# A change to a kernel

A Trainium2 kernel in raw Bass. Each change is traced through the code before it is run; then its result is given, and at the end why.

## The inputs

The reference program's inputs, by name, type and shape:

~~~text
x: float32 [1250, 512]
src: int32 [20000]
dst: int32 [20000]
L0_gnn_W: float32 [512, 512]
L0_gnn_a: float32 [1024, 1]
L0_gnn_base_w: float32 [512, 512]
L0_gnn_spline_w: float32 [512, 512, 8]
L1_gnn_W: float32 [3, 512, 512]
L1_gnn_b: float32 [3, 512]
L1_gnn_gamma: float32 [3, 512]
L1_gnn_beta: float32 [3, 512]
~~~

## The kernel

This version passes the check below. Parts that the changes do not touch are left out, as marked.

~~~python
from contextlib import ExitStack
import concourse.bass as bass
from concourse import mybir
F32 = mybir.dt.float32
F32R = mybir.dt.float32r
F16 = mybir.dt.float16
BF16 = mybir.dt.bfloat16
I32 = mybir.dt.int32
ALU = mybir.AluOpType
ACT = mybir.ActivationFunctionType
AX = mybir.AxisListType.X
P = 128
# ... lines 13 to 16 left out
NT = -(-N // P)
# ... lines 18 to 53 left out
HALVES = DC // PAIR
TWINS = SPL // 2
TURNS = TWINS * HALVES
# ... lines 57 to 72 left out
COLS = 4
# ... lines 74 to 97 left out
def build(nc, x, xT, src_flat, dst_flat, WT, a_c, wk, gwT, gvec, outT):
    c16_dram = nc.dram_tensor("c16_scratch", (P, NT, NP), F16, kind="Internal").ap()
    dv_dram = nc.dram_tensor("dv_scratch", (NP,), F32, kind="Internal").ap()
    with ExitStack() as ctx:
        def sem(name):
            return ctx.enter_context(nc.semaphore(name))
# ... lines 104 to 193 left out
        st = small("st", [NT, COLS])
        mx = small("mx", [3, NT])
        wss = small("wss", [1])
        bnd = small("bnd", [2])
        near = small("near", [NT])
# ... lines 199 to 217 left out
        gxw = later_small("gxw", [LAYERS - 1, 2])
        gxj = later_small("gxj", [LAYERS - 1, 2, DC])
        yscale = later_small("yscale", [LAYERS])
        yback = later_small("yback", [LAYERS])
        ywork = later_small("ywork", [2])
        ywi = later_small("ywi", [2], I32)
        dvl = later_small("dvl", [LAYERS, NT])
        rsd = later_small("rsd", [NT])
        assert y5[0] <= used["later"][1], y5[0]
        dT = at("dT", dvb_at, [KS, P], I32)
        sT = at("sT", dvb_at + KS * P, [KS, P], I32)
        junk = at("junk", Z4 + 11400, [8], F32)
        LOW = at("LOW", dvb_at, [NP], F32)
        kwin = at("kwin", Z4 + 2560, [STRIPS, FAN], F16)
        rwin = at("rwin", Z4 + 3200, [STRIPS, FAN], F16)
        Sel = at("Sel", Z4 + 3840, [KS, STRIPS], F16)
        dF = at("dF", Z4 + 4640, [KS], F32)
        sI = at("sI", Z4 + 4648, [STRIPS], I32)
        kall = at("kall", Z4 + 3840, [CHUNKS], F32)
        rall = at("rall", Z4 + 4000, [CHUNKS, FAN], F16)
        kcur = at("kcur", Z4 + 4320, [CHUNKS, FAN], F16)
        bank = ctx.enter_context(nc.psum_tensor("bank", [P, 8, 512], F32))
        bank16 = bank[:, :, :].rearrange("p b c -> p (b c)").bitcast(F16).rearrange("p (b c) -> p b c", b=8)
        pads_set = sem("pads_set")
        consts_set = sem("consts_set")
        consts2_set = sem("consts2_set")
        dst_in = sem("dst_in")
        src_in = sem("src_in")
        x_first = sem("x_first")
        x_in = sem("x_in")
        att_in = sem("att_in")
        wk_even = sem("wk_even")
        wk_odd = sem("wk_odd")
        xT_in = sem("xT_in")
        gw_in = sem("gw_in")
        gpar_in = sem("gpar_in")
        firsts_in = sem("firsts_in")
        firsts_done = sem("firsts_done")
        d16_set = sem("d16_set")
        s16_set = sem("s16_set")
        strips_first = sem("strips_first")
        split_done = sem("split_done")
        x_stats = sem("x_stats")
        picks_set = sem("picks_set")
        keys_done = sem("keys_done")
        rows_done = sem("rows_done")
        kwin_set = sem("kwin_set")
        rwin_set = sem("rwin_set")
        rises_set = sem("rises_set")
        rises_done = sem("rises_done")
        ctl_set = sem("ctl_set")
        onehots = sem("onehots")
        g_onehots = sem("g_onehots")
        g_onehots_used = sem("g_onehots_used")
        g_keys = sem("g_keys")
        g_kcur = sem("g_kcur")
        g_copied = sem("g_copied")
        g_counted = sem("g_counted")
        sub_counted = sem("sub_counted")
        sub_copied = sem("sub_copied")
        a_in = sem("a_in")
        wa_done = sem("wa_done")
# ... lines 280 to 285 stand in the diff
        h_turned = sem("h_turned")
        h_cols = sem("h_cols")
        strow_done = sem("strow_done")
        strow_set = sem("strow_set")
        st_done = sem("st_done")
        st_set = sem("st_set")
        sq_done = sem("sq_done")
        sq_read = sem("sq_read")
        hi_in = [sem(f"hi_in{q}") for q in range(2 * SLOTS)]
        lo_in = [sem(f"lo_in{q}") for q in range(2 * SLOTS)]
        rows_copied = sem("rows_copied")
        bent = sem("bent")
        exp_bias = sem("exp_bias")
        att_set = sem("att_set")
        inv_set = sem("inv_set")
        deg_read = sem("deg_read")
        dv_out = sem("dv_out")
        degs_done = sem("degs_done")
        degs_out = sem("degs_out")
        ln_rowstd = sem("ln_rowstd")
        dvb_set = sem("dvb_set")
        dvc_set = sem("dvc_set")
        ln_inv = sem("ln_inv")
        ln_added = sem("ln_added")
        ln_sqadded = sem("ln_sqadded")
        ln_std = sem("ln_std")
        bn_var = sem("bn_var")
        bn_std = sem("bn_std")
        ln_rows = sem("ln_rows")
        h_rows = sem("h_rows")
        h_high = sem("h_high")
        h_low = sem("h_low")
        masked = sem("masked")
        counts_final = sem("counts_final")
        exps = sem("exps")
        att_high = sem("att_high")
        att_low = sem("att_low")
        agg_unit = sem("agg_unit")
        agg_out = sem("agg_out")
        xpad_set = sem("xpad_set")
        sumsq_set = sem("sumsq_set")
        sumsq_done = sem("sumsq_done")
        wscale_set = sem("wscale_set")
        wk_high = sem("wk_high")
        wk_low = sem("wk_low")
        c16_out = sem("c16_out")
        c16_in = sem("c16_in")
        k_far = sem("k_far")
        k_near = sem("k_near")
        k_clip = sem("k_clip")
        k_sq = sem("k_sq")
        k_cube = sem("k_cube")
        k_mask = sem("k_mask")
        k_upper = sem("k_upper")
        k_lower = sem("k_lower")
        k_val = sem("k_val")
        k_silu = sem("k_silu")
        k_high = sem("k_high")
        k_low = sem("k_low")
        k_used = sem("k_used")
        kan_copied = sem("kan_copied")
        ln_sum = sem("ln_sum")
# ... lines 348 to 403 left out
        def twin(n):
            return n // TURNS, TWINS - 1 - n % TURNS // HALVES, n % HALVES
# ... lines 406 to 411 left out
        def silu_item(g, h):
            return g * HALVES + h + (2 * TURNS if g == NG - 1 else 0)
        def turn_item(n):
            return 2 * HALVES + n + (HALVES if n >= 2 * TURNS else 0)
        def silu_unit(g, h):
            return g * HALVES + h + (4 * TURNS if g == NG - 1 else 0)
        def turn_unit(n):
            return 2 * HALVES + 2 * n + (HALVES if n >= 2 * TURNS else 0)
# ... lines 420 to 423 left out
        def _(sp):
# ... lines 425 to 442 left out
            def turn_high(s):
                sp.wait_ge(att_high, s + 1)
                sp.dma_start(turned(s, 0), HL[:, s % 2, 0, :], transpose=True).then_inc(hi_in[place(s)[0]], 16)
            def turn_low(s):
                sp.wait_ge(att_low, s + 1)
                sp.dma_start(turned(s, 1), HL[:, s % 2, 1, :], transpose=True).then_inc(lo_in[place(s)[0]], 16)
            turn_high(0)
            turn_high(1)
            turn_low(0)
            turn_low(1)
            for s in range(1, NT):
                if s // 2 >= SLOTS:
                    sp.wait_ge(agg_unit, pair_done(s // 2 - SLOTS))
                if s > 1:
                    turn_high(s)
                    turn_low(s)
# ... lines 459 to 481 left out
        def _(pool):
# ... lines 483 to 514 left out
            for t in range(NT):
                d = C16[:, t, t * P:(t + 1) * P]
                nc.gpsimd.tensor_tensor(d, d, ident16[:, :], ALU.add).then_inc(cf_set, 1)
# ... lines 518 to 521 left out
        def _(act):
# ... lines 523 to 556 left out
                act.wait_ge(ln_rows, 1 if t < FIRST_TILES else 2)
                nc.scalar.activation(hx[:, t, :], hx[:, t, :], ACT.Relu, bias=lnr[:, 1, t:t + 1],
                                     scale=lnr[:, 0, t:t + 1]).then_inc(h_rows, 1)
            def turned(t):
                act.wait_ge(h_turned, t + 1)
                if t >= 2:
                    act.wait_ge(strow_done, t - 1)
                nc.scalar.copy(hT[:, t % 2, :, :], bank[:, 3, :]).then_inc(h_cols, 1)
            def dots(t):
                act.wait_ge(strow_done, t + 1)
                if t >= 2:
                    act.wait_ge(st_done, t - 1)
                nc.scalar.copy(strow[0:COLS, t % 2, :], bank[0:COLS, 2, ROW_AT:ROW_AT + P]).then_inc(strow_set, 1)
            def columns_out():
                act.wait_ge(st_done, NT)
                nc.scalar.copy(st[:, :, :].rearrange("p t k -> p (t k)"), bank[:, 2, ST_AT:ST_AT + NT * COLS]
                               ).then_inc(st_set, 1)
            def vectors():
                act.wait_ge(wa_done, 1)
                both = bank[:, 2, WA_AT:WA_AT + 2 * DC].rearrange("p (c k) -> p c k", k=2)
                nc.scalar.copy(wcol[:, :, 0:2], both)
                nc.scalar.mul(wcol[:, :, 2:3], both[:, :, 0:1], BEND)
                nc.scalar.mul(wcol[:, :, 3:4], both[:, :, 0:1], -BEND).then_inc(wa_set, 1)
                act.wait_ge(wa_set, 1)
                nc.scalar.activation(wjunk[:, :], wcol[:, :, 1:2].rearrange("p c k -> p (c k)"), ACT.Square,
                                     accum_out=wsum[:, 0:1]).then_inc(wa_squared, 1)
            def vector_bound():
                act.wait_ge(wa_norm, 1)
                nc.scalar.activation(bnd[:, 0:1], bank[:, 2, NORM_AT:NORM_AT + 1], ACT.Sqrt, bias=tiny[:, 0:1],
                                     scale=BOUND * D).then_inc(bound_in, 1)
            def rows_low(b):
                c0, c1 = b * 512, min((b + 1) * 512, NP)
                act.wait_ge(st_done, c1 // P)
                act.wait_ge(rises_set, 1)
                act.wait_ge(bound_in, 1)
                nc.scalar.activation(SHIFTED[:, c0:c1], trow[:, c0:c1], ACT.Identity, bias=bnd[:, 0:1])
                nc.scalar.mul(LOW[:, c0:c1], trow[:, c0:c1], LEAK).then_inc(rows_copied, 1)
            rows_fanned(0)
            statistics(3)
            rows_fanned(1)
            for n in range(GROUPS):
                copy_group(n)
                if n in S_STATS:
                    statistics(S_STATS[n])
                if n == VECTORS_OUT:
                    vectors()
                if n == BOUND_AT:
                    vector_bound()
                if n == ROOTS_A:
                    roots(0, *V_DONE[2], FIRST_TILES)
                if n == ROOTS_B:
                    roots(1, *V_DONE[7], NT)
                    nc.scalar.activation(mv[:, 0, 0:1], tiny[:, 0:1], ACT.Exp)
                for t in range(NT):
                    if n == TURN_AT[t]:
                        turned(t)
                for t in range(NT):
                    if n == TURN_AT[t] + 1:
                        dots(t)
                for t in range(NT):
                    if n == TURN_AT[t] - 1:
                        activations(t)
# ... lines 619 to 626 stand in the diff
                nc.scalar.activation(ex(s), ex(s), ACT.Exp, bias=bex[:, s:s + 1]).then_inc(exps, 1)
            def weight_high(s):
                act.wait_ge(inv_set, s + 1)
                if s >= 2:
                    q, full = place(s - 2)
                    act.wait_ge(hi_in[q], full)
                nc.scalar.mul(HL[:, s % 2, 0, :], ex(s), rden[:, s:s + 1]).then_inc(att_high, 1)
            def aggregated(i, k0, k1):
                t0 = GROUP_TILES[i][0] * P
                for k in range(k0, k1):
                    act.wait_ge(agg_unit, DC * i + k + 1)
                    nc.scalar.mul(AGG[:, k, t0:t0 + width_of(i)], sums_of(i, k), 1.0 / WEIGHT_SCALE).then_inc(agg_out, 1)
            def weights_high(u):
                act.wait_ge(wscale_set, 1)
                if u >= 2:
                    act.wait_ge(wk_low, u - 1)
                nc.scalar.mul(weights(u)[:, 0, :], raw_weights(u), wsc[:, 0:1]).then_inc(wk_high, 1)
            def mask(s):
                act.wait_ge(counts_final, 1)
                act.wait_ge(mask_set, s)
                if s >= ERING:
                    act.wait_ge(att_low, s - ERING + 1)
                nc.scalar.activation(mask_of(s), C16[:, s, :], ACT.Sign).then_inc(mask_set, 1)
            exponential(0)
            exponential(1)
            weight_high(0)
            for s in range(1, NT):
                weight_high(s)
                if s == 1:
                    mask(2)
                if s + 2 < NT:
                    mask(s + 2)
                if s + 1 < NT:
                    exponential(s + 1)
                if s - 1 in OUT_AFTER:
                    aggregated(OUT_AFTER[s - 1], 2, DC)
                if s in OUT_AFTER:
                    aggregated(OUT_AFTER[s], 0, 2)
                if s in WEIGHTS_AT:
                    weights_high(WEIGHTS_AT[s])
            nc.scalar.activation(mv[:, 1, 0:1], tiny[:, 0:1], ACT.Silu)
            def agg_half(g, h):
                return AGG[:, PAIR * h:PAIR * h + PAIR, g * G:(g + 1) * G]
            def as_half(ap):
                return ap.rearrange("p (c n) -> p c n", c=PAIR)
            def middle(n):
                g, j, h = twin(n)
                if n >= 3:
                    act.wait_ge(k_cube, n - 2)
                nc.scalar.activation(as_half(kr[:, n % 3, :]), agg_half(g, h), ACT.Abs, bias=cen[:, j:j + 1],
                                     scale=INV_STEP).then_inc(k_far, 1)
            def nearest(n):
                act.wait_ge(k_far, n + 1)
                nc.scalar.activation(kr[:, n % 3, :], kr[:, n % 3, :], ACT.Abs, bias=cen[:, 4:5]).then_inc(k_near, 1)
            def clipped(n):
                act.wait_ge(k_near, n + 1)
                if n >= 2:
                    act.wait_ge(k_cube, n - 1)
                nc.scalar.activation(ka[:, n % 2, :], kr[:, n % 3, :], ACT.Relu, bias=cen[:, 5:6], scale=-1.0)
                nc.scalar.activation(kr[:, n % 3, :], kr[:, n % 3, :], ACT.Relu, bias=cen[:, 6:7], scale=-1.0
                                     ).then_inc(k_clip, 1)
            def scratch_free(i):
# ... lines 689 to 696 left out
                nc.scalar.activation(kb[:, n % 2, :], kr[:, n % 3, :], ACT.Square, scale=(4.0 / 6.0) ** 0.5
                                     ).then_inc(k_sq, 1)
            def silu_of(g, h):
                act.wait_ge(agg_out, DC * AGG_NEEDED[g])
                scratch_free(silu_item(g, h))
                nc.scalar.activation(as_half(ks(silu_item(g, h))[:, :]), agg_half(g, h), ACT.Silu).then_inc(k_silu, 1)
            def silu_high(g, h):
                act.wait_ge(k_silu, g * HALVES + h + 1)
                act.wait_ge(k_used, silu_unit(g, h) + 1)
                nc.scalar.copy(BHL[:, silu_unit(g, h) % RING, 0, :, :], as_half(ks(silu_item(g, h))[:, :])
                               ).then_inc(k_high, 1)
            def turn_high(n):
                act.wait_ge(k_val, n + 1)
                if n >= 2:
                    act.wait_ge(k_lower, n - 1)
                nc.scalar.copy(kh[n % 2][:, 0, :], ks(turn_item(n))[:, :]).then_inc(k_high, 1)
            act.wait_ge(c16_out, 16 * NT)
            silu_of(0, 0)
            act.wait_ge(att_low, NT)
            silu_of(0, 1)
            silu_high(0, 0)
            silu_high(0, 1)
            aggregated(3, 0, DC)
            weights_high(2)
            weights_high(3)
            silu_of(1, 0)
            silu_of(1, 1)
            silu_high(1, 0)
            silu_high(1, 1)
            weights_high(4)
            weights_high(5)
            for s in (NT - 2, NT - 1):
                q, full = place(s)
                act.wait_ge(hi_in[q], full)
                act.wait_ge(lo_in[q], full)
            middle(0)
            nearest(0)
            clipped(0)
            squares_of(0, turn_item(0))
            aggregated(4, 0, DC)
            weights_high(6)
            weights_high(7)
            turn_high(0)
            middle(1)
            nearest(1)
            clipped(1)
            middle(2)
            nearest(2)
            for u in range(LATE, 2 * KB):
                if LATE_TURN[u - LATE] == 0:
                    weights_high(u)
            for n in range(1, NG * TURNS):
                i = turn_item(n)
                if n == 2 * TURNS:
                    silu_of(2, 0)
                    turn_high(n - 1)
                    silu_of(2, 1)
                    silu_high(2, 0)
                squares_of(n, i)
                if n + 1 < NG * TURNS:
                    clipped(n + 1)
                if n + 2 < NG * TURNS:
# ... lines 759 to 766 stand in the diff
                    if LATE_TURN[u - LATE] == n:
                        weights_high(u)
            turn_high(NG * TURNS - 1)
            def gw_squared(l, out):
                act.wait_ge(gw_in, 16 * (l + 1))
                nc.scalar.activation(out[:, :], GWf[:, :, :].rearrange("p c o -> p (c o)"), ACT.Square,
                                     accum_out=gsx[:, l, 0:1]).then_inc(gw_squares, 1)
            def width(g):
                return min((g + 1) * G, N) - g * G
            def high_part(g):
                act.wait_ge(ln_dev, g + 1)
                y = slice(g * G, g * G + width(g))
                nc.scalar.activation(XH[:, :, y], AGG[:, :, y], ACT.Relu).then_inc(x_high, 1)
            def squared(g):
                act.wait_ge(ln_dev, g + 1)
                nc.scalar.activation(sqs[g][:, :, :], AGG[:, :, g * G:(g + 1) * G], ACT.Square).then_inc(ln_sqr, 1)
            def deviations(i):
                t = slice(*LN_TILES[i])
                act.wait_ge(ln_var, i + 1)
                nc.scalar.activation(rsd[:, t], bank[:, VAR_BANKS[i], 0:t.stop - t.start], ACT.Sqrt, bias=tiny[:, 1:2],
                                     scale=1.0 / D).then_inc(ln_std, 1)
            def feature_high(l, t):
                act.wait_ge(y_done, l * NT + (t + 1))
                if l == 0:
                    act.wait_ge(ln_inv, 1 if t < LN_TILES[0][1] else 2)
                else:
                    act.wait_ge(gw_scale, l + 1)
                nc.scalar.mul(YH[:, t, :], bank[:, YB + t % YB, :], dvl[:, l, t:t + 1]).then_inc(y_high, 1)
            act.wait_ge(deg_read, 1)
            nc.scalar.activation(dvc[:, :], dvc[:, :], ACT.Sqrt, bias=1.0).then_inc(degs_out, 1)
            act.wait_ge(wk_low, 2 * KB)
            gw_squared(0, GSQ)
            act.wait_ge(k_used, (NG - 1) * UNITS + RING + 2 * HALVES)
            nc.scalar.copy(GWH[:, :, :], GWf[:, :, :]).then_inc(gw_high, 1)
            squared(0)
            squared(1)
            act.wait_ge(k_used, (NG - 1) * UNITS + RING + XH_FREE)
            high_part(0)
            high_part(1)
            deviations(0)
            feature_high(0, 0)
            feature_high(0, 1)
            squared(NG - 1)
            high_part(NG - 1)
            for t in range(2, LN_TILES[0][1]):
                feature_high(0, t)
            deviations(1)
            for t in range(*LN_TILES[1]):
                feature_high(0, t)
            for l in range(LAYERS):
                last = l == LAYERS - 1
                if l > 0:
                    for t in range(NT):
                        feature_high(l, t)
                if not last:
                    act.wait_ge(gw_in, 16 * (l + 2))
                    act.wait_ge(y_done, (l + 1) * NT)
                    nc.scalar.copy(GWH[:, :, :], GWf[:, :, :]).then_inc(gw_high, 1)
                    gw_squared(l + 1, GSQ1)
                for c in range(DC):
                    act.wait_ge(bn_var, l * DC + (c + 1))
# ... lines 828 to 837 left out
        def _(dve):
# ... lines 839 to 869 left out
            def split(i):
# ... lines 871 to 878 left out
                V.scalar_tensor_tensor(kwin[:, k0:k1, :], wide(bank[:, (0, 2)[i], k0:k1], FAN), float(NT),
                                       wide(jI[:, k0:k1], FAN), ALU.mult, ALU.add).then_inc(kwin_set, 1)
# ... lines 881 to 906 left out
            def block_squares():
                dve.wait_ge(sq_done, 1)
                V.tensor_tensor_reduce(out=JSD[:, :], in0=ident[:, :], in1=bank[:, 3, 0:P], scale=1.0, scalar=0.0,
                                       op0=ALU.mult, op1=ALU.add, accum_out=wss[:, 0:1]).then_inc(sq_read, 1)
            def order_check():
# ... lines 912 to 914 left out
                V.tensor_scalar(flat2(jrise[:, :, :]), flat2(drise[:, :, :]), 0.0, None, ALU.is_lt, ALU.add,
                                accum_out=flag[:, 0:1])
                V.tensor_scalar(rises[0:1, :], rises[0:1, :], float(WIN - 1), None, ALU.is_gt, ALU.add,
                                accum_out=flag[0:1, 1:2]).then_inc(rises_set, 1)
            def order_flag():
                dve.wait_ge(rises_done, 1)
                V.tensor_tensor(flag[0:1, 2:3], bank[0:1, 0, 0:1], flag[0:1, 1:2], ALU.add)
# ... lines 922 to 928 left out
            def bounds():
                dve.wait_ge(bound_in, 1)
                V.tensor_scalar(bnd[:, 1:2], bnd[:, 0:1], LEAK, None, ALU.mult).then_inc(bound_set, 1)
# ... lines 932 to 936 left out
                    dve.wait_ge(rwin_set, 1 if n == 0 else 2)
                    dve.wait_ge(kwin_set, 1 if n == 0 else 2)
                stationary(n % BUFS, rwin[:, n * VIS:(n + 1) * VIS, :])
                moving(n % BUFS, kwin[:, n * VIS:(n + 1) * VIS, :], onehots)
                if n == 0:
                    split(1)
                for t in V_STATS.get(n, ()):
                    row_sums(t)
                if n in V_DONE:
                    row_moments(*V_DONE[n])
                if n == ORDER:
                    order_check()
                if n == ORDER_FLAG:
                    order_flag()
                if n == BOUND_AT + 1:
                    bounds()
                if n == SCALES_A:
                    row_scales(0, *V_DONE[2], FIRST_TILES)
                if n == SCALES_B:
                    row_scales(1, *V_DONE[7], NT)
                for t in range(NT):
                    if n == TURN_AT[t] + ROUND_AT:
                        rounded(t)
            dve.wait_ge(ctl_set, 1)
            bad = dve.value_load(ctl[0:1, 0:1], min_val=0, max_val=1 << 20)
            with dve.If(bad > 0):
                dve.wait_ge(sub_copied, GROUPS)
                dve.wait_ge(g_keys, 1)
                V.tensor_copy(sI[:, 0:CHUNKS], bank[:, 6, CHUNKS:2 * CHUNKS])
                dve.drain()
                V.tensor_scalar(rI[:, 0:CHUNKS], sI[:, 0:CHUNKS], P - 1, None, ALU.bitwise_and)
                V.tensor_scalar(jI[:, 0:CHUNKS], sI[:, 0:CHUNKS], 7, None, ALU.arith_shift_right)
                dve.drain()
                V.tensor_copy(rall[:, :, :], wide(rI[:, 0:CHUNKS], FAN))
                V.scalar_tensor_tensor(kall[:, :], bank[:, 6, 0:CHUNKS], float(NT), jI[:, 0:CHUNKS], ALU.mult, ALU.add)
                dve.drain()
                with dve.Fori(0, STEPS) as n:
                    dve.drain()
                    V.tensor_scalar(kcur[:, :, :], wide(kall[:, :], FAN), koff[:, bass.ds(n, 1)], None, ALU.subtract
                                    ).then_inc(g_kcur, 1)
                    with dve.Fori(0, LOTS // 2) as q:
                        for i in range(2):
                            if i == 0:
                                dve.wait_ge(g_kcur, n + 1)
                            dve.wait_ge(g_onehots_used, n * LOTS + q * 2 + (i + 1))
                            for lot in (q * 2 + i,):
                                stationary(i, rall[:, bass.ds(lot * VIS, VIS), :])
                                moving_wide(i, kcur[:, bass.ds(lot * VIS, VIS), :], g_onehots)
                    dve.wait_ge(g_counted, n + 1)
                    V.tensor_copy(C16[:, :, bass.ds(n * SUB, SUB)], bank[:, 4, 0:WIDE].rearrange("p (d j) -> p j d", j=NT)
                                  ).then_inc(g_copied, 1)
                dve.wait_ge(g_copied, 1 + STEPS)
            V.memset(junk[:, 0:1], 0.0).then_inc(counts_final, 1)
            def largest(s):
                if s >= ERING:
                    dve.wait_ge(att_low, s - ERING + 1)
                if s < OWN_MASKS:
                    V.tensor_scalar(mask_of(s), C16[:, s, :], 1.0, None, ALU.min).then_inc(mask_set, 1)
                dve.wait_ge(rows_copied, 3)
                dve.wait_ge(mask_set, s + 1)
                V.tensor_tensor_reduce(out=mask_of(s), in0=mask_of(s), in1=SHIFTED[:, :], scale=1.0, scalar=0.0,
                                       op0=ALU.mult, op1=ALU.max, accum_out=mx[:, 0, s:s + 1]).then_inc(masked, 1)
# ... lines 999 to 1004 stand in the diff
                V.tensor_tensor(bex[:, t], mx[:, 1, t], mx[:, 2, t], ALU.min).then_inc(exp_bias, 1)
            def bent_row(s):
                dve.wait_ge(masked, s + 1)
                V.scalar_tensor_tensor(ex(s), trow, st[:, s, 2:3], LOW[:, :], ALU.add, ALU.max).then_inc(bent, 1)
            def attention(s):
                dve.wait_ge(exps, s + 1)
                V.scalar_tensor_tensor(ex(s), ex(s), 2.0, C16[:, s, :], ALU.min, ALU.mult, accum_out=den[:, s:s + 1]
                                       ).then_inc(att_set, 1)
                dve.wait_ge(att_set, s + 1)
                V.tensor_scalar(den[:, s:s + 1], den[:, s:s + 1], 1e-30, 1.0 / WEIGHT_SCALE, ALU.max, ALU.mult)
                dve.drain()
                V.reciprocal(rden[:, s:s + 1], den[:, s:s + 1]).then_inc(inv_set, 1)
            def attention_low(s):
                dve.wait_ge(att_high, s + 1)
                if s >= 2:
                    q, full = place(s - 2)
                    dve.wait_ge(lo_in[q], full)
                V.scalar_tensor_tensor(HL[:, s % 2, 1, :], ex(s), rden[:, s:s + 1], HL[:, s % 2, 0, :], ALU.mult, ALU.subtract
# ... lines 1023 to 1030 stand in the diff
                dve.drain()
                V.tensor_scalar(wsi[:, 0:1], wsc[:, 1:2].bitcast(I32), 23, None, ALU.arith_shift_right)
                dve.drain()
                V.tensor_scalar(wsi[:, 1:2], wsi[:, 0:1], 125, None, ALU.subtract)
                dve.drain()
                V.tensor_scalar(wsi[:, 0:1], wsi[:, 1:2], 1, None, ALU.arith_shift_right)
                dve.drain()
                V.tensor_scalar(wsi[:, 1:2], wsi[:, 0:1], -1, 141, ALU.mult, ALU.add)
                dve.drain()
                V.tensor_scalar(wsc[:, 0:1].bitcast(I32), wsi[:, 1:2], 23, None, ALU.arith_shift_left).then_inc(wscale_set, 1)
                dve.wait_ge(wscale_set, 1)
                V.reciprocal(wsc[:, 1:2], wsc[:, 0:1])
            def weights_low(m):
                dve.wait_ge(wk_high, m + 1)
                V.scalar_tensor_tensor(weights(m)[:, 1, :], raw_weights(m), wsc[:, 0:1], weights(m)[:, 0, :],
                                       ALU.mult, ALU.subtract).then_inc(wk_low, 1)
            def flat(ap):
                return ap.rearrange("p c n -> p (c n)")
            def cube_outer(n, i):
                dve.wait_ge(k_sq, n + 1)
                V.tensor_tensor(ks(i)[:, :], ka[:, n % 2, :], ks(i)[:, :], ALU.mult)
            def cube_inner(n):
                V.tensor_tensor(kb[:, n % 2, :], kr[:, n % 3, :], kb[:, n % 2, :], ALU.mult).then_inc(k_cube, 1)
            def spline(n, i):
                dve.wait_ge(k_cube, n + 1)
                V.tensor_tensor(ks(i)[:, :], ks(i)[:, :], kb[:, n % 2, :], ALU.subtract).then_inc(k_val, 1)
            def above(n):
                g, j, h = twin(n)
                dve.wait_ge(agg_out, DC * AGG_NEEDED[g])
                V.tensor_scalar(km[:, :].rearrange("p (c n) -> p c n", c=PAIR),
                                AGG[:, PAIR * h:PAIR * h + PAIR, g * G:(g + 1) * G], (j - 1.5) / INV_STEP, None,
                                ALU.is_ge).then_inc(k_mask, 1)
            def silu_low(g, h):
                i = silu_item(g, h)
                dve.wait_ge(k_high, i + 1)
                slot = BHL[:, silu_unit(g, h) % RING, :, :, :]
                V.tensor_tensor(flat(slot[:, 1, :, :]), ks(i)[:, :], flat(slot[:, 0, :, :]), ALU.subtract).then_inc(k_low, 1)
            def turn_low(n):
                i = turn_item(n)
                dve.wait_ge(k_high, i + 1)
                V.tensor_tensor(kh[n % 2][:, 1, :], ks(i)[:, :], kh[n % 2][:, 0, :], ALU.subtract).then_inc(k_low, 1)
            def both(u):
                return BHL[:, u % RING, :, :, :].rearrange("p i c n -> p i (c n)")
            def upper(n):
                u = turn_unit(n)
                dve.wait_ge(k_low, turn_item(n) + 1)
                dve.wait_ge(k_mask, n + 1)
                dve.wait_ge(k_used, u + 1)
                mask = bass.AP(km[:, :].tensor, km[:, :].offset, [km[:, :].ap[0], [0, 2], km[:, :].ap[1]])
                V.tensor_tensor(both(u), kh[n % 2], mask, ALU.mult).then_inc(k_upper, 1)
            def lower(n):
                u = turn_unit(n)
                dve.wait_ge(k_upper, n + 1)
                dve.wait_ge(k_used, u + 2)
                V.tensor_tensor(both(u + 1), kh[n % 2], both(u), ALU.subtract).then_inc(k_lower, 1)
            def copied(g):
                dve.wait_ge(k_used, g * UNITS + (UNITS + RING))
                dve.wait_ge(xT_in, 16)
                dve.wait_ge(xpad_set, 1)
                for c in range(DC):
# ... lines 1091 to 1099 stand in the diff
            attention(1)
            attention_low(0)
            attention_low(1)
            largest(2)
            bent_row(2)
            bias_column(2)
            largest(3)
            for s in range(2, NT):
                attention(s)
                if s + 1 < NT:
                    if s > 2:
                        largest(s + 1)
                    bent_row(s + 1)
                    bias_column(s + 1)
                attention_low(s)
                if s == SQUARES_STEP:
                    block_squares()
                    dve.wait_ge(degs_done, 1)
                    V.tensor_copy(dvc[:, :], bank[:, 3, DEG_AT:DEG_AT + NT]).then_inc(deg_read, 1)
                    dve.wait_ge(sq_read, 1)
                    V.tensor_copy(wsc[:, 0:1], wss[:, 0:1]).then_inc(sumsq_set, 1)
                if s == SCALE_STEP:
                    weight_scale()
            weights_low(0)
            weights_low(1)
            silu_low(0, 0)
            silu_low(0, 1)
            weights_low(2)
            weights_low(3)
            silu_low(1, 0)
            silu_low(1, 1)
            weights_low(4)
            weights_low(5)
            cube_outer(0, turn_item(0))
            cube_inner(0)
            spline(0, turn_item(0))
            dve.wait_ge(agg_unit, DC * len(GROUP_TILES))
            weights_low(6)
            weights_low(7)
            above(0)
            turn_low(0)
            upper(0)
            lower(0)
            for u in range(LATE, 2 * KB):
                if LATE_TURN[u - LATE] == 0:
                    weights_low(u)
            def input_bounds():
                dve.wait_ge(gpar_in, 16)
                V.memset(gsx[:, 0, 1:2], 2.0)
                for l in range(1, LAYERS):
                    for k in range(2):
                        q = gpar[:, 1 + k, l, :]
                        V.tensor_tensor_reduce(out=gxj[:, l - 1, k, :], in0=q, in1=q, scale=1.0, scalar=0.0, op0=ALU.mult,
                                               op1=ALU.add, accum_out=gxw[:, l - 1, k:k + 1])
                dve.drain()
                for l in range(1, LAYERS):
                    ins = V.scalar_tensor_tensor(gsx[:, l, 1:2], gxw[:, l - 1, 0:1], float(NGP), gxw[:, l - 1, 1:2],
                                                 ALU.mult, ALU.add)
# ... lines 1158 to 1164 stand in the diff
                    upper(n - 1)
                    lower(n - 1)
                    silu_low(2, 0)
                if n >= TURNS and n % TURNS == TURNS // 2:
                    copied(n // TURNS - 1)
                if n == TURNS + 2:
                    input_bounds()
                cube_outer(n, i)
# ... lines 1173 to 1179 stand in the diff
                    upper(n - 1)
# ... lines 1181 to 1186 stand in the diff
            above(NG * TURNS - 1)
            turn_low(NG * TURNS - 1)
            upper(NG * TURNS - 1)
            lower(NG * TURNS - 1)
            def chunk_sum(out, src, part, done):
                V.tensor_tensor(out, src[:, 0, :], src[:, 1, :], ALU.add)
                V.tensor_tensor(part[:, :], src[:, 2, :], src[:, 3, :], ALU.add)
                dve.drain()
                V.tensor_tensor(out, out, part[:, :], ALU.add).then_inc(done, 1)
            def added(g):
                chunk_sum(lnxs[g][:, :], XT[:, :, g * G:(g + 1) * G], lnps[g], ln_added)
            def centered(g):
                dve.wait_ge(ln_sum, g + 1)
                for c in range(DC):
                    ins = V.scalar_tensor_tensor(AGG[:, c, g * G:(g + 1) * G], bank[:, MEAN_BANKS[g], 0:G], -1.0 / D,
                                                 XT[:, c, g * G:(g + 1) * G], ALU.mult, ALU.add)
                ins.then_inc(ln_dev, 1)
            def squares_added(g):
                dve.wait_ge(ln_sqr, g + 1)
                dve.drain()
                chunk_sum(LNS[:, g * G:(g + 1) * G], sqs[g], lnps[g], ln_sqadded)
            def split_low(g):
                dve.wait_ge(x_high, g + 1)
                y = slice(g * G, min((g + 1) * G, N))
                V.scalar_tensor_tensor(XL[:, :, y], AGG[:, :, y], 0.0, XH[:, :, y].bitcast(F32), ALU.max, ALU.subtract
                                       ).then_inc(x_low, 1)
            def inverse(i):
                t = slice(*LN_TILES[i])
                dve.wait_ge(ln_std, i + 1)
                V.reciprocal(rsd[:, t], rsd[:, t])
                dve.drain()
                V.tensor_tensor(dvl[:, 0, t], dvl[:, 0, t], rsd[:, t], ALU.mult).then_inc(ln_inv, 1)
            def feature_scale(l):
                dve.wait_ge(gw_sums, l + 1)
                V.tensor_copy(ywork[:, :], bank[:, SUM_BANK[l], 0:2])
                dve.drain()
                V.scalar_tensor_tensor(ywork[:, 0:1], ywork[:, 0:1], 2.0, ywork[:, 1:2], ALU.mult, ALU.mult)
                dve.drain()
                V.tensor_scalar(ywork[:, 1:2], ywork[:, 0:1], 1e-30, None, ALU.add)
                dve.drain()
                V.tensor_scalar(ywi[:, 0:1], ywork[:, 1:2].bitcast(I32), 23, None, ALU.arith_shift_right)
                dve.drain()
                V.tensor_scalar(ywi[:, 1:2], ywi[:, 0:1], 125, None, ALU.subtract)
                dve.drain()
                V.tensor_scalar(ywi[:, 0:1], ywi[:, 1:2], 1, None, ALU.arith_shift_right)
                dve.drain()
                V.tensor_scalar(ywi[:, 1:2], ywi[:, 0:1], -1, 141, ALU.mult, ALU.add)
                dve.drain()
                V.tensor_scalar(yscale[:, l:l + 1].bitcast(I32), ywi[:, 1:2], 23, None, ALU.arith_shift_left)
                dve.drain()
                V.reciprocal(yback[:, l:l + 1], yscale[:, l:l + 1])
                V.tensor_scalar(dvl[:, l, :], dvc[:, :], yscale[:, l:l + 1], None, ALU.mult).then_inc(gw_scale, 1)
            def feature_low(l, t):
                dve.wait_ge(y_high, l * NT + (t + 1))
                V.scalar_tensor_tensor(YL[:, t, :], bank[:, YB + t % YB, :], dvl[:, l, t:t + 1], YH[:, t, :],
                                       ALU.mult, ALU.subtract).then_inc(y_low, 1)
            dve.wait_ge(degs_out, 1)
            V.reciprocal(dvc[:, :], dvc[:, :]).then_inc(dvc_set, 1)
            added(0)
            added(1)
            centered(0)
            centered(1)
# ... lines 1249 to 1269 left out
            def finish(l, c, last):
                if last:
                    for i, (k, n0, n1) in enumerate(PIECES):
                        if k == c:
                            dve.wait_ge(relu_set, l * DC + (i + 1))
                            V.tensor_tensor(Z[:, c, n0:n1], Z[:, c, n0:n1], XT[:, c, n0:n1], ALU.add).then_inc(out_set, 1)
# ... lines 1276 to 1279 left out
            for l in range(LAYERS):
# ... lines 1281 to 1284 left out
                for c in range(DC):
# ... lines 1286 to 1301 left out
                    V.tensor_tensor(bnc[:, 3, c:c + 1], bnm[:, 0:1], b, ALU.add)
# ... lines 1303 to 1306 left out
                    V.scalar_tensor_tensor(bnc[:, 1, c:c + 1], bnc[:, 3, c:c + 1], bnc[:, 0, c:c + 1], beta,
                                           ALU.mult, ALU.add).then_inc(bn_set, 1)
# ... lines 1309 to 1314 left out
        def _(pe):
# ... lines 1316 to 1381 left out
            def row_spread(t):
# ... lines 1383 to 1385 left out
                mm(bank[:, t // 4, t % 4 * P:(t % 4 + 1) * P], down(ident[0:COLS, 1:2]), row, start=True, stop=True
                   ).then_inc(st_done, 1)
# ... lines 1388 to 1508 left out
            for g in range(NG):
# ... lines 1510 to 1512 left out
                for t in range(TURNS):
                    n, u = g * TURNS + t, HALVES + 2 * t
# ... lines 1515 to 1518 left out
                    if g == 2 and t == TURNS - 3:
# ... lines 1520 to 1527 left out
                    if g == 2 and t == TURNS - 2:
# ... lines 1529 to 1614 left out
~~~

## The check

Each version is built for the chip and then run in the instruction-level simulator with its race detector on. The run must end, and the outputs must be finite and agree with the reference within bounds. A version can fail by a data race, a semaphore race, a deadlock, NaN or inf, wrong values, a read of memory that it has not written, or a refusal by the build. The simulator fills memory that was never written with NaN and refuses most reads of bytes that still belong to an earlier tile. The race detector takes semaphore waits and drains, with what follows from them, as order. Queue order serves between TensorE's matmuls and transposes, except in the row-tile case below; on another engine it does not order a compute instruction's write after an earlier compute instruction's read, whatever the distance. It also counts as data races, when nothing orders them, two engines on one PSUM bank and 32-partition quadrant, reads included; two matmuls from different row tiles of one tiling mode into one bank and quadrant; and two Pool instructions in which different Q7 cores both read or both write the same 16 partitions, the cores being counted from each operand's start partition. A wait on an engine's compute instruction covers its earlier compute instructions. Most reads of SBUF or PSUM bytes last written under another tensor's name are refused, padding included.

## Change 1, to the kernel above

~~~diff
--- before.py
+++ after.py
@@ -280,6 +280,7 @@
         wa_set = sem("wa_set")
         wa_squared = sem("wa_squared")
         mask_set = sem("mask_set")
+        near_set = sem("near_set")
         wa_norm = sem("wa_norm")
         bound_in = sem("bound_in")
         bound_set = sem("bound_set")
@@ -619,8 +620,8 @@
                 for b in range(2):
                     if n == ROWS_AT[b]:
                         rows_low(b)
+            rows_low(2)
             columns_out()
-            rows_low(2)
             def exponential(s):
                 act.wait_ge(bent, s + 1)
                 act.wait_ge(exp_bias, s + 1)
@@ -759,8 +760,10 @@
                     middle(n + 2)
                 if n == 2 * TURNS:
                     silu_high(2, 1)
-                elif n >= 2:
+                elif n >= 3:
                     turn_high(n - 1)
+                elif n == 1:
+                    turn_high(n)
                 if n + 2 < NG * TURNS:
                     nearest(n + 2)
                 for u in range(LATE, 2 * KB):
@@ -999,6 +1002,7 @@
             def bias_column(s):
                 t = slice(s, s + 1)
                 dve.wait_ge(masked, s + 1)
+                dve.wait_ge(near_set, 1)
                 V.scalar_tensor_tensor(mx[:, 1, t], mx[:, 0, t], -1.0, near[:, t], ALU.mult, ALU.add)
                 V.scalar_tensor_tensor(mx[:, 2, t], mx[:, 0, t], -LEAK, bnd[:, 1:2], ALU.mult, ALU.add)
                 dve.drain()
@@ -1023,8 +1027,6 @@
                                        ).then_inc(att_low, 1)
             dve.wait_ge(sub_counted, GROUPS)
             dve.wait_ge(sub_copied, GROUPS)
-            dve.wait_ge(st_done, NT)
-            dve.wait_ge(st_set, 1)
             def weight_scale():
                 dve.wait_ge(sumsq_done, 1)
                 V.tensor_scalar(wsc[:, 1:2], bank[:, 3, 0:1], 1e-30, None, ALU.add)
@@ -1091,9 +1093,13 @@
                     xc = XT[:, c, g * G:(g + 1) * G]
                     ins = V.scalar_tensor_tensor(xc, bank[:, 4 * (g % 2) + c, 0:G], wsc[:, 1:2], xc, ALU.mult, ALU.add)
                 ins.then_inc(kan_copied, 1)
-            V.tensor_scalar(near[:, :], st[:, :, 3:4].rearrange("p t k -> p (t k)"), bnd[:, 0:1], None, ALU.add)
             for s in range(2):
                 largest(s)
+                if s == 0:
+                    dve.wait_ge(st_done, NT)
+                    dve.wait_ge(st_set, 1)
+                    V.tensor_scalar(near[:, :], st[:, :, 3:4].rearrange("p t k -> p (t k)"), bnd[:, 0:1], None, ALU.add
+                                    ).then_inc(near_set, 1)
                 bent_row(s)
                 bias_column(s)
             attention(0)
@@ -1158,7 +1164,7 @@
                 ins.then_inc(gx_set, 1)
             for n in range(1, NG * TURNS):
                 i = turn_item(n)
-                fresh = n in (1, 2 * TURNS)
+                fresh = n in (1, 2, 2 * TURNS)
                 if n == 2 * TURNS:
                     above(n - 1)
                     turn_low(n - 1)
@@ -1173,7 +1179,7 @@
                 if not fresh:
                     above(n - 1)
                     turn_low(n - 1)
-                elif n > 1:
+                elif n == 2 * TURNS:
                     silu_low(2, 1)
                 cube_inner(n)
                 if not fresh:
@@ -1181,6 +1187,11 @@
                 spline(n, i)
                 if not fresh:
                     lower(n - 1)
+                if n == 1:
+                    above(n)
+                    turn_low(n)
+                    upper(n)
+                    lower(n)
                 for u in range(LATE, 2 * KB):
                     if LATE_TURN[u - LATE] == n:
                         weights_low(u)
~~~

### Trace

1. Hunks in order.
 - New semaphore `near_set`.
 - ACT: `rows_low(2)` moves ahead of `columns_out()`. Touches PSUM bank 2, `SHIFTED`, `LOW`, `st`, `rows_copied`, `st_set`.
 - ACT spline loop: `turn_high(1)` moves from n=2 to n=1. Touches `kh[1]`, `k_high`, `k_val`.
 - `bias_column` gains a wait on `near_set`.
 - DVE loses its waits on `st_done` NT and `st_set` 1 before the attention part.
 - `near` is computed after `largest(0)`, behind those two waits.
 - DVE: `fresh` gains n=2; the `elif` narrows to n == 2*TURNS; `above/turn_low/upper/lower(1)` move to the end of n=1. Touches `km`, `kh[1]`, `BHL`, `k_mask`, `k_low`, `k_upper`, `k_lower`.

2. ACT swap. `rows_low(2)` has c1 = NP and waits `st_done` c1 // P. With NP as NT tiles of 128 that is NT, the count `columns_out` also waits for. It also waits `rises_set` and `bound_in` itself, so it borrows nothing from `columns_out`. Both instructions read PSUM, on one engine. Their outputs (`SHIFTED`, `LOW`, `st`) have separate names. The swap has this effect: `rows_copied` 3 no longer implies that `columns_out` is finished. Does a printed waiter on `rows_copied` 3 need that? Only `largest` waits on it, and `largest` reads `C16`, `mask_of` and `SHIFTED`, never `st` or PSUM. Closed for the printed lines.

3. PSUM pairings. While ACT still reads bank 2 in `columns_out`, which PSUM does DVE touch? The Trainium skill's page on PSUM says that even two reads by different engines on one bank and quadrant collide. After `counts_final`, DVE runs `largest(0)` (no PSUM), then waits `st_set` 1, then the `near` op (SBUF only), then `bent_row(0)`, which reads `trow`. `rows_low(2)` and `columns_out` precede the `st_set` increment. So the first DVE read of `trow` comes after ACT's last read there. `dve.wait_ge(st_set, 1)` closes it.

4. `near`. It reads `st[:, :, 3:4]`, written by `columns_out` and covered by `st_set`. It also reads `bnd[:, 0:1]`, written by `vector_bound`; DVE waited `bound_in` in `bounds()`. Both are SBUF operands, with an fp32 [P,1] scalar and one ALU op, the same instruction as before. Does `bias_column(0)` see `near`? Previously the `masked` wait covered it, because `near` came before `largest`. Now `masked` 1 precedes `near`, and the new `dve.wait_ge(near_set, 1)` supplies the read-after-write. `near_set` is incremented once, before `bias_column(0)` is issued. `bnd[:, 1:2]` is written by `bounds()`, earlier on DVE than `masked` 1, so that wait covers it. `bent_row(0)` needs `st[:, 0, 2:3]` and `LOW`: `st_set` and `rows_copied` 3 were both waited.

5. Deadlock at the start of attention? `largest(0)` waits `mask_set` 1 (its own DVE increment, if OWN_MASKS > 0, as before) and `rows_copied` 3 (ACT). ACT reaches `rows_low(2)` and `columns_out` without needing `bent` or `exp_bias`; `exponential(0)` stands behind both. No cycle.

6. The earlier write of `mask_of(0)`. In `largest(0)` the `tensor_scalar` into `mask_of(0)` stands before the `rows_copied` wait. It used to follow `st_done` NT. Could those bytes be ones that PE or ACT still reads? The remaining cover is `sub_counted` GROUPS and `sub_copied` GROUPS, and a wait on an engine's compute instruction covers its earlier compute instructions. ACT's `turned` and `dots` run inside its GROUPS loop, at `TURN_AT[t]` and one later. What may be unfinished is the tail: the last `strow` traffic, the last `row_spread`, `rows_low(2)` and `columns_out`. Only an overlay of `mask_of(0)` on those operands would race. The addresses of `mask_of`, `hT` and `strow` are left out, so no printed line shows such an overlay or excludes it. `near`, `st` and `bnd` are separate small tensors. The place remains a risk.
 - The reduction that follows does wait `rows_copied` 3, hence `st_done` NT through ACT.

7. ACT `turn_high` enumeration. Before the loop: 0. n=1: 1. n=2: neither arm. n=3: 2. n=4: 3. At n=2*TURNS the top runs `turn_high(2*TURNS - 1)` and the later arm is `silu_high(2, 1)`. Then n-1 again, and the last one after the loop. Each runs once, in order, if TURNS > 1. `k_high`: four `silu_high` give 4 (HALVES taken as 2, from four calls), turn 0 gives 5, turn 1 gives 6. `turn_low(1)` waits `turn_item(1) + 1` = 4+1+1 = 6. It agrees.

8. Does ACT at n=1 wait for something DVE issues only later? `turn_high(1)` waits `k_val` 2, incremented by `spline(1)`. DVE at n=1 runs `cube_outer(1)` (waits `k_sq` 2, from `squares_of(1)`, earlier on ACT), `cube_inner(1)`, then `spline(1)` (`k_cube` 2). `above/turn_low(1)` come after `spline(1)`. So the chain is `squares_of(1)`, `spline(1)`, `turn_high(1)`, `turn_low(1)`. No cycle. `kh[1]` is at its first use, hence no `k_lower` wait. The wait on `k_val` 2 guards it as at the old place.

9. DVE n=1 tail. `above(1)` writes `km` after `upper(0)` read it; queue order alone does not order that write. `lower(0)` waited `k_upper` 1, so it is ordered. `upper(1)` waits `k_low` 6 (four silu lows, turn 0, turn 1), `k_mask` 2 and `k_used` 7. `lower(1)` waits `k_upper` 2 and `k_used` 8. At n=3 `above(2)` rewrites `km` behind `lower(1)`'s `k_upper` 2. `turn_low(2)` rewrites `kh[0][:, 1]`, read by `lower(0)`: `turn_high(2)` waited `k_lower` 1, and `turn_low(2)` waits `k_high` 7. Ordered.

10. `k_used` 7 and 8 are now demanded before the DVE's `weights_low` of `LATE_TURN` 1. Can PE be stuck on those weights? `copied` waits `g * UNITS + (UNITS + RING)`, so the counter runs RING ahead of units consumed. 8 therefore asks for units below 8-RING, all before unit 7. Units 0-5 (silu units and turn 0) are already written, and weights 0-7 plus the turn-0 late ones are already lowered. A first turn would need only low-numbered weights. PE's exact waits are left out, but the demand never reaches turn 1's own units when RING is 2 or more. No cycle appears.

11. n=2 is now fresh: `cube_outer(2)`, `cube_inner(2)`, `spline(2)`, the same shape as n=1. The narrowed `elif` keeps `silu_low(2, 1)` off n=2, correctly. ACT `squares_of(3)` overwrites `kb[1]`, read by `spline(1)`: ACT has waited `k_val` 2, now earlier than before. `squares_of(4)` needs `spline(2)`: `turn_high(2)` at n=3 waits `k_val` 3, unchanged. `clipped(3)` waits `k_cube` 2 and `middle(4)` waits `k_cube` 2, both met by n=1. `scratch_free` is partly hidden, but `turn_low(1)` only comes earlier. Middle and last turns: from n=3 on the order is the old one, and n=2*TURNS is unchanged.

12. Weighing. Counts, slots and waits agree at every printed place, and no fault was found. The riskiest new read, `bent_row(0)` on banks 0-2 beside `columns_out`, is closed by `dve.wait_ge(st_set, 1)`. What stays open is the hidden placement of `mask_of(0)`, whose failure would be a data race. The forecast is a pass.

Verdict before the run: it passes the check (chance of passing: 84 in 100).

### Result

The version passed the check.

## Why change 1 passed

A near version failed with a data race:

~~~text
RaceCondition: Single-core race (core 0)
READ(near_132) without proper synchronization with prior op WRITE(near_132) which is DVE instruction #134, but this READ is only synchronized with DVE instructions through #133.
Prior Instruction I-1597 : DVE TensorScalarPtr wait:S[st_set]>=1 out=[dt.float32@near_132_set:[[10, 128], [1, 10]]] in=[dt.float32@st_128_set+3:[[40, 128], [4, 10]], dt.float32@bnd_131_set:[[2, 128], [1, 1]]] op0=AluOpType.add reverse0=False op1=AluOpType.bypass reverse1=False apply_transpose=False is_tensor_scalar_addr=False is_scalar_tensor_tensor=False is_tensor_tensor_scan=False negate_second_output=False 
[cut]
~~~

From that version to this one:

~~~diff
--- before.py
+++ after.py
@@ -281,4 +281,5 @@
         wa_squared = sem("wa_squared")
         mask_set = sem("mask_set")
+        near_set = sem("near_set")
         wa_norm = sem("wa_norm")
         bound_in = sem("bound_in")
@@ -1002,4 +1003,5 @@
                 t = slice(s, s + 1)
                 dve.wait_ge(masked, s + 1)
+                dve.wait_ge(near_set, 1)
                 V.scalar_tensor_tensor(mx[:, 1, t], mx[:, 0, t], -1.0, near[:, t], ALU.mult, ALU.add)
                 V.scalar_tensor_tensor(mx[:, 2, t], mx[:, 0, t], -LEAK, bnd[:, 1:2], ALU.mult, ALU.add)
@@ -1097,5 +1099,6 @@
                     dve.wait_ge(st_done, NT)
                     dve.wait_ge(st_set, 1)
-                    V.tensor_scalar(near[:, :], st[:, :, 3:4].rearrange("p t k -> p (t k)"), bnd[:, 0:1], None, ALU.add)
+                    V.tensor_scalar(near[:, :], st[:, :, 3:4].rearrange("p t k -> p (t k)"), bnd[:, 0:1], None, ALU.add
+                                    ).then_inc(near_set, 1)
                 bent_row(s)
                 bias_column(s)
~~~

The move most likely to break is `near`. In the passing kernel its `tensor_scalar` stood before `largest(0)`. The wait on `masked` 1 in `bias_column(0)` then covered it, since a wait on an engine's compute instruction covers its earlier compute instructions. After the change `near` is written after `largest(0)`, whose reduce increments `masked`. That wait therefore stops one instruction short.

The near version lacks only `near_set`, and its message gives this gap: the write of `near` is DVE instruction #134, while the read is synchronized only through #133. `.then_inc(near_set, 1)` on the write and `dve.wait_ge(near_set, 1)` before `near[:, t]` is read supply the missing order. The rule comes from the check and the message. The Trainium skill's page on VectorE agrees for hardware: its DRAIN does not make a same-engine read-after-write safe.

The inputs of `near` stay guarded by `dve.wait_ge(st_set, 1)`. That wait also keeps `bent_row(0)`, which reads `trow`, behind ACT's reads in `rows_low(2)` and `columns_out()`. In the spline part `turn_high(1)` waits `k_val` 2 from `spline(1)`, and `turn_low(1)` waits `k_high` 6, so the earlier turn has its producers first.

The trace in hindsight. The forecast was right. Step 4 decided it: `masked` 1 now precedes `near`, and `near_set` supplies the read-after-write; the near version's message confirms exactly that. Step 12 names `bent_row(0)` as the riskiest read, while the run points at `near`, which step 4 had already closed. Step 6 left the placement of `mask_of(0)` open because its address is left out; the pass settles that for the checker only. Step 10 rested on the left-out waits of PE; the run shows no deadlock there.

To carry over. When a write is moved past the instruction whose semaphore a later same-engine reader waits on, check that the reader's wait still reaches the write; if not, the reader needs a wait that does (for instance on an increment of the write itself or of a later compute instruction of that engine) or an explicit drain between the two.
